# Step count of the mix generator in the vector program, interleaved with the edge-attention loop

A Trainium2 kernel in raw Bass, reviewed for correctness before it was run.

## The reference

~~~python
import numpy as np
import jax
import jax.numpy as jnp
def _softmax(x, axis=-1):
    return jax.nn.softmax(x, axis=axis)
def _gelu(x):
    return jax.nn.gelu(x, approximate=True)
def _silu(x):
    return jax.nn.silu(x)
def _sigmoid(x):
    return jax.nn.sigmoid(x)
def _layernorm(x, axis=-1, eps=1e-05):
    m = jnp.mean(x, axis=axis, keepdims=True)
    v = jnp.var(x, axis=axis, keepdims=True)
    return (x - m) / jnp.sqrt(v + eps)
def _scatter_add(tgt, idx, src, axis=0):
    return tgt.at[idx].add(src)
def _segment_sum(src, seg, n):
    return jax.ops.segment_sum(src, seg, n)
kernel_name = 'mk_gps_d1_gnn_r8_71651f'
def setup_inputs(seed: int=0):
    np.random.seed(seed)
    _w = jnp.asarray
    def _rec_inputs():
        import jax
        import jax.numpy as jnp
        _gk = jax.random.key(seed)
        x = -8.776e-05 + 1 * jax.random.normal(jax.random.fold_in(_gk, 1), (6250, 256), jnp.float32)
        src = jax.random.randint(jax.random.fold_in(_gk, 2), (100000,), 0, 6250, jnp.int32)
        dst = jnp.minimum((6250 * jax.random.uniform(jax.random.fold_in(_gk, 3), (100000,)) ** 2.0).astype(jnp.int32), 49999)
        _o = jnp.argsort(dst, stable=True)
        src = src[_o]
        dst = dst[_o]
        edge_type_8 = jax.random.randint(jax.random.fold_in(_gk, 12), (100000,), 0, 8, jnp.int32)
        node_type_4 = jax.random.randint(jax.random.fold_in(_gk, 13), (6250,), 0, 4, jnp.int32)
        return (x, src, dst, edge_type_8, node_type_4)
    x, src, dst, edge_type_8, node_type_4 = _rec_inputs()
    def _L0_gnn_setup():
        import jax, jax.numpy as jnp
        import numpy as np
        N_NODES = 2500
        N_EDGES = 40000
        IN_DIM = 256
        OUT_DIM = 256
        N_HEADS = 4
        D_K = OUT_DIM // N_HEADS
        N_NTYPES = 4
        N_RELS = 8
        SQRT_DK = float(np.sqrt(D_K))
        def _typed_matmul(x, W, node_type):
            all_t = jnp.einsum('ni,tio->tno', x, W)
            return all_t[node_type, jnp.arange(x.shape[0])]
        key = jax.random.key(seed)
        ks = jax.random.split(key, 12)
        xav = lambda k, shape, fan: jax.random.normal(k, shape, jnp.float32) * (1.0 / np.sqrt(fan))
        return {'h': jax.random.normal(ks[0], (N_NODES, IN_DIM), jnp.float32), 'k_linears': xav(ks[1], (N_NTYPES, IN_DIM, OUT_DIM), IN_DIM), 'q_linears': xav(ks[2], (N_NTYPES, IN_DIM, OUT_DIM), IN_DIM), 'v_linears': xav(ks[3], (N_NTYPES, IN_DIM, OUT_DIM), IN_DIM), 'a_linears': xav(ks[4], (N_NTYPES, OUT_DIM, OUT_DIM), OUT_DIM), 'relation_att': xav(ks[5], (N_RELS, N_HEADS, D_K, D_K), D_K), 'relation_msg': xav(ks[6], (N_RELS, N_HEADS, D_K, D_K), D_K), 'relation_pri': jnp.ones((N_RELS, N_HEADS), jnp.float32), 'skip': jnp.ones((N_NTYPES,), jnp.float32), 'node_type': jax.random.randint(ks[7], (N_NODES,), 0, N_NTYPES), 'etype': jnp.sort(jax.random.randint(ks[8], (N_EDGES,), 0, N_RELS)), 'row_idx': jax.random.randint(ks[9], (N_EDGES,), 0, N_NODES), 'col_idx': jax.random.randint(ks[10], (N_EDGES,), 0, N_NODES)}
    _L0_gnn_all = _L0_gnn_setup()
    _L0_gnn_in = {k: v for k, v in _L0_gnn_all.items() if k in ('k_linears', 'q_linears', 'v_linears', 'a_linears', 'relation_att', 'relation_msg', 'relation_pri', 'skip')}
    del _L0_gnn_all
    def _L0_mix_setup():
        import jax, jax.numpy as jnp
        import numpy as np
        NHEAD = 8
        ATT_EPS = 1e-06
        LN_EPS = 1e-05
        def _layernorm(x, g, b):
            mu = jnp.mean(x, axis=-1, keepdims=True)
            var = jnp.mean(jnp.square(x - mu), axis=-1, keepdims=True)
            return (x - mu) * jax.lax.rsqrt(var + LN_EPS) * g + b
        key = jax.random.key(seed)
        ks = jax.random.split(key, 7)
        N, L, C = (4, 2048, 256)
        s = 1.0 / np.sqrt(C)
        return {'x': jax.random.normal(ks[0], (N, L, C), jnp.float32), 'Wq': jax.random.normal(ks[1], (C, C), jnp.float32) * s, 'Wk': jax.random.normal(ks[2], (C, C), jnp.float32) * s, 'Wv': jax.random.normal(ks[3], (C, C), jnp.float32) * s, 'Wm': jax.random.normal(ks[4], (C, C), jnp.float32) * s, 'W1': jax.random.normal(ks[5], (2 * C, 2 * C), jnp.float32) * (1.0 / np.sqrt(2 * C)), 'W2': jax.random.normal(ks[6], (2 * C, C), jnp.float32) * (1.0 / np.sqrt(2 * C)), 'g1': jnp.ones((C,), jnp.float32), 'b1': jnp.zeros((C,), jnp.float32), 'g2': jnp.ones((C,), jnp.float32), 'b2': jnp.zeros((C,), jnp.float32)}
    _L0_mix_all = _L0_mix_setup()
    _L0_mix_in = {k: v for k, v in _L0_mix_all.items() if k in ('Wq', 'Wk', 'Wv', 'Wm', 'W1', 'W2', 'g1', 'b1', 'g2', 'b2')}
    del _L0_mix_all
    def _L0_ffn_setup():
        import jax, jax.numpy as jnp
        import numpy as np
        B, S, D = (8, 512, 256)
        H = 4 * D
        CAPACITY = 0.5
        key = jax.random.key(seed)
        ks = jax.random.split(key, 6)
        x = jax.random.normal(ks[0], (B, S, D), dtype=jnp.float32)
        attention_mask = jnp.zeros((B, 1, 1, S), dtype=jnp.float32)
        wr = jax.random.normal(ks[1], (D, 1), dtype=jnp.float32) * 0.02
        br = jnp.zeros((1,), dtype=jnp.float32)
        w1 = jax.random.normal(ks[2], (D, H), dtype=jnp.float32) * 0.02
        b1 = jnp.zeros((H,), dtype=jnp.float32)
        w2 = jax.random.normal(ks[3], (H, D), dtype=jnp.float32) * 0.02
        b2 = jnp.zeros((D,), dtype=jnp.float32)
        return {'x': x, 'attention_mask': attention_mask, 'wr': wr, 'br': br, 'w1': w1, 'b1': b1, 'w2': w2, 'b2': b2}
    _L0_ffn_all = _L0_ffn_setup()
    _L0_ffn_in = {k: v for k, v in _L0_ffn_all.items() if k in ('attention_mask', 'wr', 'br', 'w1', 'b1', 'w2', 'b2')}
    del _L0_ffn_all
    return {'x': x, 'src': src, 'dst': dst, 'edge_type_8': edge_type_8, 'node_type_4': node_type_4, 'L0_gnn_k_linears': _L0_gnn_in['k_linears'], 'L0_gnn_q_linears': _L0_gnn_in['q_linears'], 'L0_gnn_v_linears': _L0_gnn_in['v_linears'], 'L0_gnn_a_linears': _L0_gnn_in['a_linears'], 'L0_gnn_relation_att': _L0_gnn_in['relation_att'], 'L0_gnn_relation_msg': _L0_gnn_in['relation_msg'], 'L0_gnn_relation_pri': _L0_gnn_in['relation_pri'], 'L0_gnn_skip': _L0_gnn_in['skip'], 'L0_mix_Wq': _L0_mix_in['Wq'], 'L0_mix_Wk': _L0_mix_in['Wk'], 'L0_mix_Wv': _L0_mix_in['Wv'], 'L0_mix_Wm': _L0_mix_in['Wm'], 'L0_mix_W1': _L0_mix_in['W1'], 'L0_mix_W2': _L0_mix_in['W2'], 'L0_mix_g1': _L0_mix_in['g1'], 'L0_mix_b1': _L0_mix_in['b1'], 'L0_mix_g2': _L0_mix_in['g2'], 'L0_mix_b2': _L0_mix_in['b2'], 'L0_ffn_attention_mask': _L0_ffn_in['attention_mask'], 'L0_ffn_wr': _L0_ffn_in['wr'], 'L0_ffn_br': _L0_ffn_in['br'], 'L0_ffn_w1': _L0_ffn_in['w1'], 'L0_ffn_b1': _L0_ffn_in['b1'], 'L0_ffn_w2': _L0_ffn_in['w2'], 'L0_ffn_b2': _L0_ffn_in['b2']}
def reference(x, src, dst, edge_type_8, node_type_4, L0_gnn_k_linears, L0_gnn_q_linears, L0_gnn_v_linears, L0_gnn_a_linears, L0_gnn_relation_att, L0_gnn_relation_msg, L0_gnn_relation_pri, L0_gnn_skip, L0_mix_Wq, L0_mix_Wk, L0_mix_Wv, L0_mix_Wm, L0_mix_W1, L0_mix_W2, L0_mix_g1, L0_mix_b1, L0_mix_g2, L0_mix_b2, L0_ffn_attention_mask, L0_ffn_wr, L0_ffn_br, L0_ffn_w1, L0_ffn_b1, L0_ffn_w2, L0_ffn_b2):
    import jax
    import jax.numpy as jnp
    def _L0_gnn_ref(h, k_linears, q_linears, v_linears, a_linears, relation_att, relation_msg, relation_pri, skip, node_type, etype, row_idx, col_idx):
        import jax, jax.numpy as jnp
        import numpy as np
        N_NODES = 2500
        N_EDGES = 40000
        IN_DIM = 256
        OUT_DIM = 256
        N_HEADS = 4
        D_K = OUT_DIM // N_HEADS
        N_NTYPES = 4
        N_RELS = 8
        SQRT_DK = float(np.sqrt(D_K))
        def _typed_matmul(x, W, node_type):
            all_t = jnp.einsum('ni,tio->tno', x, W)
            return all_t[node_type, jnp.arange(x.shape[0])]
        n = h.shape[0]
        k = _typed_matmul(h, k_linears, node_type).reshape(n, N_HEADS, D_K)
        q = _typed_matmul(h, q_linears, node_type).reshape(n, N_HEADS, D_K)
        v = _typed_matmul(h, v_linears, node_type).reshape(n, N_HEADS, D_K)
        q_att = jnp.einsum('nhd,rhde->rnhe', q, relation_att)
        v_msg = jnp.einsum('nhd,rhde->rnhe', v, relation_msg)
        aw_q_edge = q_att[etype, col_idx]
        msg_edge = v_msg[etype, row_idx]
        attn_score = jnp.sum(aw_q_edge * k[row_idx], axis=-1)
        score = attn_score * (relation_pri[etype] / SQRT_DK)
        m = jax.ops.segment_max(score, col_idx, num_segments=n)
        ex = jnp.exp(score - m[col_idx])
        denom = jax.ops.segment_sum(ex, col_idx, num_segments=n)
        alpha = ex / denom[col_idx]
        agg = jax.ops.segment_sum(alpha[..., None] * msg_edge, col_idx, num_segments=n)
        agg = agg.reshape(n, OUT_DIM)
        out = _typed_matmul(agg, a_linears, node_type)
        out = jax.nn.sigmoid(skip)[node_type][:, None] * out
        return out
    def _L0_mix_ref(x, Wq, Wk, Wv, Wm, W1, W2, g1, b1, g2, b2):
        import jax, jax.numpy as jnp
        import numpy as np
        NHEAD = 8
        ATT_EPS = 1e-06
        LN_EPS = 1e-05
        def _layernorm(x, g, b):
            mu = jnp.mean(x, axis=-1, keepdims=True)
            var = jnp.mean(jnp.square(x - mu), axis=-1, keepdims=True)
            return (x - mu) * jax.lax.rsqrt(var + LN_EPS) * g + b
        N, L, C = x.shape
        H = NHEAD
        D = C // H
        q = (x @ Wq).reshape(N, L, H, D)
        k = (x @ Wk).reshape(N, L, H, D)
        v = (x @ Wv).reshape(N, L, H, D)
        Q = jax.nn.elu(q) + 1.0
        K = jax.nn.elu(k) + 1.0
        v = v / L
        KV = jnp.einsum('nshd,nshv->nhdv', K, v)
        Z = 1.0 / (jnp.einsum('nlhd,nhd->nlh', Q, K.sum(axis=1)) + ATT_EPS)
        msg = jnp.einsum('nlhd,nhdv,nlh->nlhv', Q, KV, Z) * L
        msg = msg.reshape(N, L, C) @ Wm
        msg = _layernorm(msg, g1, b1)
        h = jnp.concatenate([x, msg], axis=-1) @ W1
        h = jax.nn.relu(h) @ W2
        msg = _layernorm(h, g2, b2)
        return x + msg
    def _L0_ffn_ref(x, attention_mask, wr, br, w1, b1, w2, b2):
        import jax, jax.numpy as jnp
        import numpy as np
        B, S, D = (8, 512, 256)
        H = 4 * D
        CAPACITY = 0.5
        b, s, d = x.shape
        weights = (jnp.einsum('bsd,do->bso', x, wr) + br)[..., 0]
        k = max(1, int(CAPACITY * s))
        kk = k - 1 if k > 1 else 1
        _, idx = jax.lax.top_k(weights, k)
        sel_idx = idx[:, :kk]
        sel = jnp.take_along_axis(x, sel_idx[:, :, None], axis=1)
        h = jax.nn.gelu(jnp.einsum('bkd,dh->bkh', sel, w1) + b1)
        y = jnp.einsum('bkh,hd->bkd', h, w2) + b2
        w_sel = jnp.take_along_axis(weights, sel_idx, axis=1)
        y = y * w_sel[..., None]
        batch_idx = jnp.arange(b)[:, None]
        processed = jnp.zeros_like(x).at[batch_idx, sel_idx].set(y)
        return processed + x
    xn = _layernorm(x, axis=-1)
    x = x + _L0_gnn_ref(xn, L0_gnn_k_linears, L0_gnn_q_linears, L0_gnn_v_linears, L0_gnn_a_linears, L0_gnn_relation_att, L0_gnn_relation_msg, L0_gnn_relation_pri, L0_gnn_skip, node_type_4, edge_type_8, src, dst) + _L0_mix_ref(xn[None], L0_mix_Wq, L0_mix_Wk, L0_mix_Wv, L0_mix_Wm, L0_mix_W1, L0_mix_W2, L0_mix_g1, L0_mix_b1, L0_mix_g2, L0_mix_b2)[0]
    x = x + _L0_ffn_ref(_layernorm(x, axis=-1)[None], L0_ffn_attention_mask, L0_ffn_wr, L0_ffn_br, L0_ffn_w1, L0_ffn_b1, L0_ffn_w2, L0_ffn_b2)[0]
    return x
_drawn_inputs = setup_inputs
def setup_inputs(seed=0):
    import zlib
    import numpy as np
    out = dict(_drawn_inputs(seed))
    spreads = {'L0_gnn_relation_pri': (1.0, 0.6),
     'L0_gnn_skip': (1.0, 0.6),
     'L0_mix_g1': (1.0, 0.2),
     'L0_mix_b1': (0.0, 0.268),
     'L0_mix_g2': (1.0, 0.2),
     'L0_mix_b2': (0.0, 0.1),
     'L0_ffn_b1': (0.0, 0.8),
     'L0_ffn_b2': (0.0, 0.8)}
    factors = {'L0_ffn_wr': 7.318, 'L0_ffn_w1': 8.0, 'L0_ffn_w2': 7.966}
    for name, (base, spread) in spreads.items():
        noise = np.random.default_rng([zlib.crc32(name.encode()), seed]).standard_normal(out[name].shape)
        drawn = base * np.exp(spread * noise) if base else spread * noise
        out[name] = jnp.asarray(drawn.astype(out[name].dtype))
    for name, factor in factors.items():
        out[name] = (out[name] * factor).astype(out[name].dtype)
    return out
~~~

## The kernel before

This version deadlocked:

~~~text
DeadlockException: Deadlock detected!
simulate(): machine quiescent with 29 timeline(s) still parked — deadlock:
  core 0 I-14715: parked on SemWait { wait: SyncWait { sync_type: semaphore, id: 106, ant_name: Some("bank6_full"), wait_mode: sem_ge_imm, wait_value: Some(63), wait_reg: None }, receive_overhead_ns: 4 }
  core 0 I-19690: parked on SemWait { wait: SyncWait { sync_type: semaphore, id: 106, ant_name: Some("bank6_full"), wait_mode: sem_ge_imm, wait_value: Some(62), wait_reg: None }, receive_overhead_ns: 7 }
  core 0 I-19692: parked on DeviceAcquire { device: Engine { engine: DVE, component: WAIT_STAGE }, role: OTHER, parts: DeviceParts { mask: 65535, mode: 0 } }
  core 0 I-19694: parked on DeviceAcquire { device: Engine { engine: DVE, component: WAIT_STAGE }, role: OTHER, parts: DeviceParts { mask: 65535, mode: 0 } }
  core 0 I-19695: parked on DeviceAcquire { device: Engine { engine: DVE, component: WAIT_STAGE }, role: OTHER, parts: DeviceParts { mask: 65535, mode: 0 } }
  core 0 I-19697: parked on DeviceAcquire { device: Engine { engine: DVE, component: WAIT_STAGE }, role: OTHER, parts: DeviceParts { mask: 65535, mode: 0 } }
  core 0 I-19699: parked on DeviceAcquire { device: Engine { engine: DVE, component: WAIT_STAGE }, role: OTHER, parts: DeviceParts { mask: 65535, mode: 0 } }
  core 0 I-19701: parked on DeviceAcquire { device: Engine { engine: DVE, component: WAIT_STAGE }, role: OTHER, parts: DeviceParts { mask: 65535, mode: 0 } }
[cut]
~~~

Parts that the change does not touch are left out, as marked.

~~~python
import numpy as np
import concourse.bass as bass
from concourse import mybir
f32, i32, i16, bf16 = mybir.dt.float32, mybir.dt.int32, mybir.dt.int16, mybir.dt.bfloat16
ALU = mybir.AluOpType
ACT = mybir.ActivationFunctionType
AX = mybir.AxisListType
PEENG, DVEENG, POOLENG, SPENG = mybir.EngineType.PE, mybir.EngineType.DVE, mybir.EngineType.Pool, mybir.EngineType.SP
P = 128
N, E, C = 6250, 100000, 256
NT = -(-N // P)
NP = NT * P
LAST = N - (NT - 1) * P
GT = 4
NG = -(-NT // GT)
CC = C // P
H, DK = 4, 64
R, T = 8, 4
MT = 2
MG = -(-NT // MT)
MIX_STEPS, MIX_DELAY = 1.3, 10
WINDOW_TILE, TURN_TILE, FLAG_TILE = 5, 8, 16
NTS = (N + T * (P - 1)) // P
KQV, KV = 3 * C, 2 * C
CH = 256
HALF = CH // P
NCH = E // CH + (1 if E % CH else 0) + NT - 1
GC = 8
SG = -(-NCH // GC)
NPAIR = SG * GC // 2
PG = GC // 2
ROWS = GC * HALF
SLOTS = ROWS + 2
WEIGH_LAG, SUM_LAG, ADD_LAG = 5, 6, 7
CG = -(-NCH // P)
NCP = CG * P
EP, EF = 125, 800
EPAD = E + 3 * P
EALL = 1 + EPAD
BIG = 1e30
LN_EPS, ATT_EPS = 1e-5, 1e-6
FF = 4 * C
FC = FF // P
KK = int(0.5 * N) - 1
KT = -(-KK // P)
KLAST = KK - (KT - 1) * P
KG = -(-KT // GT)
AW = C + H
HM = 32
HC = P // HM
VX = P + 1
NX, NGX, NKQV, NZ, INV_RING = 3, 4, 3, 3, 7
NR, NRB, NQ3, NFR = 16, 3, 3, 3
NX1, NMA, NY = 3, 3, 3
RADIX = 16
# ... lines 56 to 60 left out
class Psum:
    def __init__(self, nc):
        self.bank = [nc.alloc_psum_tensor(f"bank{i}", [P, 512], f32) for i in range(8)]
        self.full = [nc.alloc_semaphore(f"bank{i}_full") for i in range(8)]
        self.empty = [nc.alloc_semaphore(f"bank{i}_empty") for i in range(8)]
# ... lines 66 to 76 left out
class DmaRing:
    def __init__(self, nc, name, n, parts=1):
        self.sems, self.parts = [nc.alloc_semaphore(f"{name}{i}") for i in range(n)], parts
# ... lines 80 to 94 left out
def sort_edges(nc, d_dst, d_row, d_sorted, d_place, d_total, room, iota_row, iota_p, unsorted):
    G = nc.gpsimd
    BLOCKS = -(-E // P)
    NODES = NP + P
    NF = NODES // P
    work, dma = nc.alloc_semaphore("sort_work"), nc.alloc_semaphore("sort_dma")
# ... lines 101 to 176 left out
def build(nc, x, src, dst, etype, ntype, kW, qW, vW, aW, att, msg, pri, skip, mWq, mWk, mWv, mWm,
          mW1, mW2, g1, b1, g2, b2, wr, br, fw1, fb1, fw2, fb2, out):
    V, A, G, TE, S = nc.vector, nc.scalar, nc.gpsimd, nc.tensor, nc.sync
    d_dst = nc.dram_tensor("edge_dst", (EALL, 1), f32)
    d_row = nc.dram_tensor("edge_row", (EALL, 1), f32)
    d_sorted = [nc.dram_tensor("sorted_" + q, (EPAD, 1), f32) for q in ("dst", "row")]
    d_place = nc.dram_tensor("next_place", (NP + P, 1), f32)
    d_total = nc.dram_tensor("block_total", (P, 1), f32)
    d_rel = nc.dram_tensor("chunk_rel", (NCP, CH), bf16)
    d_brk = nc.dram_tensor("chunk_breaks", (NCP, HALF * 3 * P), bf16)
    d_link = nc.dram_tensor("row_links", (3, NCP * HALF), f32)
    d_off = nc.dram_tensor("chunk_off", (2, NCP), i16)
    d_base = nc.dram_tensor("base", (NP, C), f32)
    d_xn = nc.dram_tensor("xn", (NP, C), f32)
    d_xT = nc.dram_tensor("xT", (CC, P, NP), f32)
    d_kv = nc.dram_tensor("kv", (NP + NTS * P, KV), f32)
    d_q3 = nc.dram_tensor("q_parts", (NP + NTS * P, 3 * C), bf16)
    d_tab = nc.dram_tensor("table", (NP * R, KV), f32)
    d_pair = nc.dram_tensor("xl_and_sum", (NP, 2 * C), f32)
    ARENA, E_SIZE = 53200, 5400
    arena = nc.alloc_sbuf_tensor("arena", [P, ARENA], f32)
# ... lines 198 to 214 left out
    KVX = view(room(CC * (P + HC)), CC * (P + HC), "p (c n) -> p c n", c=CC)
# ... lines 216 to 253 left out
    W = [view(lo + c * T * KQV, T * KQV) for c in range(CC)]; lo += CC * T * KQV
# ... lines 255 to 261 left out
    BD = [view(lo + i * CC * R * DK, CC * R * DK, "p (c r n) -> p c r n", c=CC, r=R) for i in range(2)]; lo += 2 * CC * R * DK
    zin = [view(lo + i * KV, KV) for i in range(NZ)]; lo += NZ * KV
    zT = [view(lo + i * KV, KV, "p (m n) -> p m n", m=4) for i in range(2)]; lo += 2 * KV
    WKV = view(lo, CC * 2 * C, "p (c n) -> p c n", c=CC); lo += CC * 2 * C
# ... lines 266 to 302 left out
    WIN = CH + 2
# ... lines 304 to 312 left out
    WQ = view(lo, CC * C, "p (c n) -> p c n", c=CC); lo += CC * C
    WM = view(lo, CC * C, "p (c n) -> p c n", c=CC); lo += CC * C
# ... lines 315 to 317 left out
    MW = MT * P
    xTs = [view(lo + i * CC * MW, CC * MW, "p (c n) -> p c n", c=CC) for i in range(2)]; lo += 2 * CC * MW
    QT = view(lo, CC * MW, "p (c n) -> p c n", c=CC); lo += CC * MW
    QE = view(lo, CC * MW, "p (c n) -> p c n", c=CC); lo += CC * MW
# ... lines 322 to 362 left out
    MA = [view(lo + i * CC * T * P, CC * T * P, "p (t c n) -> p t c n", t=T, c=CC) for i in range(NMA)]; lo += NMA * CC * T * P
# ... lines 364 to 373 left out
    PRO, TAB, ALL = (0, 1, 2, 3, 4), (0, 1, 2, 3, 4, 5, 6, 7), (0, 1, 2, 3, 4, 5, 6, 7)
    QB, SB, GB, BG = (0, 1), (2, 3), (4, 5), (6, 7)
    KV_ACC, INV = (5, 6), 7
    C_A, C_L, C_IN, C_EX, C_F = P, P + H * SLOTS, P + 2 * H * SLOTS, P + 2 * H * SLOTS + 2, P + 2 * H * SLOTS + 2 + H * ROWS
    def sem(name):
        return nc.alloc_semaphore(name)
# ... lines 380 to 411 left out
    N_WIN = 2 * CG
    N_ATT = CC * 2 * 2
    LAST_TAB = (NT - 2, NT - 1)
# ... lines 415 to 1034 left out
    def vector_program():
# ... lines 1036 to 1186 left out
        V.wait_ge(inv_used, NT)
        V.wait_ge(numbers, 4)
        t = step(V.tensor_scalar(w_off, bank[7][:, 0:NTS], -1.0, None, ALU.add))
        V.wait_ge(dve_step, t)
        t = step(V.scalar_tensor_tensor(out=w_cmp, in0=w_off, scalar=0.0, in1=own_row, op0=ALU.is_lt, op1=ALU.mult))
        V.wait_ge(dve_step, t)
        t = step(V.tensor_tensor(out=w_off, in0=w_off, in1=w_cmp, op=ALU.add))
        V.wait_ge(dve_step, t)
        V.tensor_copy(node_i, w_off).then_inc(slots_known, 1)
        V.tensor_scalar(from_i, w_off, float(N), None, ALU.min).then_inc(slots_known, 1)
        V.wait_ge(kv_acc, NT)
        V.wait_ge(mix_cleared, 1)
        for c in range(CC):
            V.scalar_tensor_tensor(out=KVX[:, c, 0:P], in0=bank[KV_ACC[c]][:, 0:P], scalar=1.0 / N, in1=bmask, op0=ALU.mult, op1=ALU.mult)
            ins = V.tensor_scalar(KVX[:, c, P:], bmask[:, ::HM], bank[KV_ACC[c]][:, P:VX], None, ALU.mult)
        ins.then_inc(kvx_ready, 1)
        V.wait_ge(att_in, 16 * N_ATT)
        for c in range(CC):
            for r0 in range(0, R, 4):
                b, k = psum.at("att", c, r0)
                V.wait_ge(full[b], k)
                for r in range(r0, r0 + 4):
                    for h2 in range(2):
                        half = slice(h2 * DK, (h2 + 1) * DK)
                        lo_ = (r - r0) * P + h2 * DK
                        ins = V.tensor_scalar(BD[0][half, c, r, :], bank[b][half, lo_:lo_ + DK],
                                              priP[half, c, r:r + 1], float(1.0 / np.sqrt(DK)), ALU.mult, ALU.mult)
                ins.then_inc(empty[b], 1)
        V.wait_ge(base_summed, NG)
        for g in (NG - 2, NG - 1):
            V.wait_ge(xn_out.sem(g), xn_out.done(g))
        for g in range(NG - NX, NG):
            V.wait_ge(base_out.sem(g), base_out.done(g))
        V.memset(nxt_i, 2 ** 24).then_inc(edge_room, 1)
        V.wait_ge(edges_in, 16 * 4)
        V.tensor_copy(nxt, nxt_i)
        V.tensor_copy(ed, ed_i).then_inc(edge_rows, 1)
        V.wait_ge(edge_rows, 1)
        V.tensor_tensor(out=junk[:, 0:EF - 1], in0=ed[:, 1:EF], in1=ed[:, 0:EF - 1], op=ALU.is_lt)
        t = step(V.tensor_tensor(out=junk[:, EF - 1:EF], in0=nxt, in1=ed[:, EF - 1:EF], op=ALU.is_lt))
        V.wait_ge(dve_step, t)
        t_cnt_ = step(V.tensor_reduce(cnt[:, NT:NT + 1], junk, AX.X, ALU.add))
        V.scalar_tensor_tensor(out=ed_i.bitcast(f32), in0=es_i, scalar=float(R), in1=et_i, op0=ALU.mult, op1=ALU.add).then_inc(edge_rows, 1)
        V.memset(padv[:, 0:3], float(4 * NP)).then_inc(edge_room, 1)
        V.memset(padv[:, 3:6], 0.0).then_inc(edge_room, 1)
        V.memset(padv[:, 6:7], -1.0).then_inc(edge_room, 1)
        def q_lowest(s):
            V.wait_ge(q_mid, s + 1)
            V.tensor_tensor(out=q3[s % NKQV][:, 2, :], in0=q_rest[s % 2], in1=q3[s % NKQV][:, 1, :], op=ALU.subtract).then_inc(q_low, 1)
        for s in range(NTS):
            if s < NT:
                V.wait_ge(dve_step, t_cnt_)
                ins = V.tensor_scalar(junk, ed, float(P * (s + 1)), None, ALU.is_lt, ALU.add, accum_out=cnt[:, s:s + 1])
                if s < NT - 1:
                    t_cnt_ = step(ins)
                else:
                    ins.then_inc(edge_rows, 1)
            V.wait_ge(q_high, s + 1)
            b, k = psum.at("kqv", s, 1)
            if s >= 2:
                V.wait_ge(q_low, s - 1)
            V.tensor_tensor(out=q_rest[s % 2], in0=bank[b][:, 0:C], in1=q3[s % NKQV][:, 0, :], op=ALU.subtract).then_inc(empty[b], 1)
            if s:
                q_lowest(s - 1)
        q_lowest(NTS - 1)
        b, k = psum.at("cnt")
        V.wait_ge(full[b], k)
        V.tensor_copy(unsorted, bank[b][:, NT:NT + 1]).then_inc(chunks_known, 1)
        V.tensor_copy(edge_end, bank[b][:, 0:NT]).then_inc(empty[b], 1)
        V.wait_ge(empty[b], k)
        V.tensor_copy(n_edge[:, 0:1], edge_end[:, 0:1])
        t = step(V.tensor_tensor(out=n_edge[:, 1:NT], in0=edge_end[:, 1:NT], in1=edge_end[:, 0:NT - 1], op=ALU.subtract))
        V.wait_ge(dve_step, t)
        t = step(V.tensor_scalar(nci, n_edge, float(CH - 1), None, ALU.add))
        V.wait_ge(dve_step, t)
        t = step(V.tensor_scalar(nci, nci, int(np.log2(CH)), None, ALU.arith_shift_right))
        V.wait_ge(dve_step, t)
        t = step(V.tensor_copy(n_chunk, nci))
        V.wait_ge(dve_step, t)
        t = step(V.tensor_tensor_scan(out=chunk_end, data0=n_chunk, data1=n_chunk, initial=0.0, op0=ALU.add, op1=ALU.bypass))
        V.wait_ge(numbers, 5)
        for g in range(CG):
            V.wait_ge(dve_step, t)
            t = step(V.tensor_scalar(cmp_, chunk_end, iota_c[:, g:g + 1], None, ALU.is_le))
            V.wait_ge(dve_step, t)
            t = step(V.tensor_reduce(c_tile[:, g:g + 1], cmp_, AX.X, ALU.add))
            for q, o in ((n_edge, c_e0), (n_chunk, c_c0)):
                V.wait_ge(dve_step, t)
                t = step(V.tensor_tensor(out=pr, in0=cmp_, in1=q, op=ALU.mult))
                V.wait_ge(dve_step, t)
                t = step(V.tensor_reduce(o[:, g:g + 1], pr, AX.X, ALU.add))
        V.wait_ge(dve_step, t)
        t = step(V.tensor_tensor(out=c_c0, in0=iota_c, in1=c_c0, op=ALU.subtract))
        V.wait_ge(dve_step, t)
        t = step(V.tensor_scalar(c_c0, c_c0, float(CH), None, ALU.mult))
        V.wait_ge(dve_step, t)
        V.tensor_scalar(start_i, c_c0, float(E), None, ALU.min).then_inc(chunks_known, 1)
        t = step(V.tensor_scalar(c_tile, c_tile, float(NT - 1), None, ALU.min))
        V.wait_ge(dve_step, t)
        V.tensor_scalar(offs[:, 0, :], c_tile, float(P), None, ALU.mult)
        V.tensor_scalar(offs[:, 1, :], c_tile, float(AW), None, ALU.mult).then_inc(chunks_known, 1)
        t = step(V.tensor_scalar(ctile_p, c_tile, float(P), None, ALU.mult))
        V.wait_ge(win_in, 16 * N_WIN)
        V.wait_ge(dve_step, t)
        for g in range(CG):
            t = step(V.tensor_scalar(drow[:, g, :], drow[:, g, :], ctile_p[:, g:g + 1], float(P), ALU.subtract, ALU.min))
        V.wait_ge(dve_step, t)
        V.tensor_copy(rel_bf, drow[:, :, 1:CH + 1]).then_inc(rel_ready, 1)
        t = step(V.tensor_tensor(out=other, in0=drow[:, :, 1:WIN], in1=drow[:, :, 0:WIN - 1], op=ALU.not_equal))
        V.wait_ge(dve_step, t)
        for j in range(HALF):
            t = step(V.tensor_scalar(brk[:, :, j, 0, :], other[:, :, j * P:(j + 1) * P], -BIG, None, ALU.mult))
        V.wait_ge(dve_step, t)
        for j in range(HALF):
            step(V.memset(brk[:, :, j, 0, 0:1], 0.0))
            t = step(V.memset(brk[:, :, j, 2, P - 1:P], 0.0))
        V.wait_ge(dve_step, t)
        for g in range(CG):
            for j in range(HALF):
                row = brk[:, g, j]
                step(V.tensor_tensor_scan(out=row[:, 1, :], data0=row[:, 0, :], data1=row[:, 0, :], initial=0.0, op0=ALU.min, op1=ALU.min))
                t = step(V.tensor_tensor_scan(out=row[:, 2, 0:P - 1][:, ::-1], data0=row[:, 0, 1:P][:, ::-1], data1=row[:, 0, 1:P][:, ::-1],
                                              initial=0.0, op0=ALU.min, op1=ALU.min))
        V.wait_ge(dve_step, t)
        for j in range(HALF):
            step(V.tensor_scalar(linkP[:, 2, :, j:j + 1], other[:, :, j * P:j * P + 1], -BIG, None, ALU.mult))
            t = step(V.tensor_scalar(linkP[:, 1, :, j:j + 1], other[:, :, (j + 1) * P:(j + 1) * P + 1], -BIG, None, ALU.mult))
        V.wait_ge(dve_step, t)
        t = step(V.tensor_tensor(out=linkP[:, 0], in0=linkP[:, 2], in1=brk[:, :, :, 1, P - 1], op=ALU.min))
        V.tensor_tensor(out=linkP[:, 1], in0=linkP[:, 1], in1=brk[:, :, :, 1, P - 1], op=ALU.min).then_inc(brk_ready, 1)
        V.wait_ge(dve_step, t)
        for o, d_ in ((0, relE), (1, idxE)):
            for g in range(CG):
                b, k = psum.at("edge", o, g)
                V.wait_ge(full[b], k)
                V.tensor_copy(d_[:, g, :, :], bank[b][:, 0:CH].rearrange("p (j c) -> p j c", j=HALF)).then_inc(empty[b], 1)
        V.wait_ge(first_in, 16)
        V.tensor_copy(first_f, first_bf).then_inc(first_ready, 1)
        b, k = psum.at("first")
        V.wait_ge(full[b], k)
        V.tensor_scalar(first_is, bank[b][:, 0:SG], iota_p, None, ALU.is_equal).then_inc(empty[b], 1)
        def normalise(name, g, n):
            b, k = psum.at(name, g)
            V.wait_ge(full[b], k)
            for i in range(n):
                t = step(V.bn_stats(stats[:, i, :], bank[b][:, i * C:(i + 1) * C]))
            V.wait_ge(dve_step, t)
            for i in range(n):
                t = step(V.bn_aggr(mv[:, i, :], stats[:, i, :]))
            V.wait_ge(dve_step, t)
            t = step(V.tensor_scalar(var[:, 0:n], mv[:, 0:n, 1], LN_EPS, None, ALU.add))
            t = rsqrt(var[:, 0:n], rstd[:, 0:n], nt_tmp[:, 0:n], t)
            V.wait_ge(dve_step, t)
            V.scalar_tensor_tensor(out=shift[:, 0:n], in0=mv[:, 0:n, 0], scalar=-1.0, in1=rstd[:, 0:n],
                                   op0=ALU.mult, op1=ALU.mult).then_inc(norm_ready, 1)
        def mix():
            yield
            yield
            V.wait_ge(mixw_in, 16 * 8)
            for g in range(MG):
                n = len(mtiles(g))
                w = n * P
                b, k = psum.at("wq", g)
                V.wait_ge(empty[b], k)
                V.scalar_tensor_tensor(out=QT[:, :, 0:w], in0=QE[:, :, 0:w], scalar=1.0, in1=QT[:, :, 0:w],
                                       op0=ALU.min, op1=ALU.add).then_inc(q_elu, 1)
                yield
                if g:
                    V.wait_ge(mix_base, g)
                for i in range(n):
                    b, k = psum.at("ap", g, i)
                    both = bank[b][:, 0:CC * (P + HC)].rearrange("p (c n) -> p c n", c=CC)
                    V.wait_ge(full[b], k)
                    t = step(V.tensor_scalar(zn[:, i], both[:, :, P:], ATT_EPS, None, ALU.add))
                    V.wait_ge(dve_step, t)
                    t = step(V.reciprocal(zn[:, i], zn[:, i]))
                    V.wait_ge(dve_step, t)
                    for c in range(CC):
                        ins = V.scalar_tensor_tensor(
                            out=xh[:, i, c * P:(c + 1) * P].rearrange("p (h d) -> p h d", h=HC), in0=both[:, c, 0:P].rearrange("p (h d) -> p h d", h=HC),
                            scalar=float(N), in1=zn[:, i, c, :].unsqueeze(2).to_broadcast([P, HC, HM]), op0=ALU.mult, op1=ALU.mult)
                    ins.then_inc(empty[b], 1)
                yield
                yield
                normalise("wm", g, n)
                yield
                yield
                yield
                yield
                yield
                normalise("w2", g, n)
                yield
                b, k = psum.at("w2", g)
                V.wait_ge(empty[b], k)
                V.wait_ge(mbase_in.sem(g), mbase_in.done(g))
                t = step(V.tensor_tensor(out=xh[:, 0:n, :], in0=xh[:, 0:n, :], in1=g2row.unsqueeze(1).to_broadcast([P, n, C]), op=ALU.mult))
                V.wait_ge(dve_step, t)
                t = step(V.tensor_tensor(out=xh[:, 0:n, :], in0=xh[:, 0:n, :], in1=b2row.unsqueeze(1).to_broadcast([P, n, C]), op=ALU.add))
                V.wait_ge(dve_step, t)
                V.tensor_tensor(out=base[g % 2][:, 0:n, :], in0=base[g % 2][:, 0:n, :], in1=xh[:, 0:n, :], op=ALU.add).then_inc(mix_base, 1)
        V.wait_ge(xT_out, 16 * NG)
        for b in GB:
            V.wait_ge(empty[b], psum.at("tables")[b])
            V.memset(bank[b][0:1, C_A:C_A + 2 * H * SLOTS], -BIG)
        for i in LAST_TAB:
            V.wait_ge(tab_out.sem(i), tab_out.done(i))
        for i in range(NFR):
            ins = V.memset(links[i], -BIG)
        V.memset(acc, 0.0).then_inc(acc_cleared, 1)
        V.wait_ge(acc_cleared, 1)
        V.wait_ge(off_in, 16)
        def make_oh(p):
            V.wait_ge(relB_in.sem(p), relB_in.done(p))
            if p >= 2:
                b, k = psum.at("q", 2 * p - 3)
                V.wait_ge(full[b], k)
            V.tensor_scalar(oh[p % 2], relB[p % NRB], iota_p, None, ALU.is_equal).then_inc(oh_made, 1)
        def score(p):
            V.wait_ge(rows_in.sem(p), rows_in.done(p))
            if p:
                V.wait_ge(scored, p)
            for i, c in enumerate((2 * p, 2 * p + 1)):
                b, k = psum.at("q", c)
                V.wait_ge(full[b], k)
                V.tensor_tensor(out=prod[:, i * HALF * C:(i + 1) * HALF * C].rearrange("p (j n) -> p j n", j=HALF),
                                in0=bank[b][:, :].rearrange("p (j n) -> p j n", j=HALF), in1=ring[:, c % NR, :, 0:C], op=ALU.mult).then_inc(empty[b], 1)
                V.wait_ge(empty[b], k)
            g, at_ = divmod(p, PG)
            if at_ == 0 and g >= 2:
                V.wait_ge(rows_turned, g - 1)
            V.tensor_reduce(Sg[g % 2][:, :, 2 * at_:2 * at_ + 2, :].rearrange("p h c j -> p c j h"),
                            prod.rearrange("p (c j h d) -> p c j h d", c=2, j=HALF, h=H), AX.X, ALU.add).then_inc(scored, 1)
        def row_tops(g):
            V.wait_ge(rows_turned, g + 1)
            V.wait_ge(brk_in.sem(g), brk_in.done(g))
            marks, s_ = breaks[g % NFR], bank[GB[g % 2]][0:H * ROWS, 0:P]
            t = step(V.tensor_tensor_scan(out=run, data0=marks[:, 0:P], data1=s_, initial=-BIG, op0=ALU.add, op1=ALU.max))
            V.wait_ge(dve_step, t)
            V.tensor_tensor_scan(out=top_row[g % 2][:, ::-1], data0=marks[:, 1:P + 1][:, ::-1], data1=run[:, ::-1],
                                 initial=-BIG, op0=ALU.add, op1=ALU.max).then_inc(tops_made, 1)
        def chain_rows(g):
            V.wait_ge(ends_turned, g + 1)
            ends, marks = bank[GB[g % 2]][0:1, :], links[g % NFR]
            flat = "p h s -> p (h s)"
            step(V.tensor_tensor_scan(out=runL.rearrange(flat), data0=marks[:, 0].rearrange(flat), data1=ends[:, C_L:C_L + H * SLOTS],
                                      initial=-BIG, op0=ALU.add, op1=ALU.max))
            t = step(V.tensor_tensor_scan(out=runA.rearrange(flat)[:, ::-1], data0=marks[:, 1].rearrange(flat)[:, ::-1],
                                          data1=ends[:, C_A:C_A + H * SLOTS][:, ::-1], initial=-BIG, op0=ALU.add, op1=ALU.max))
            V.wait_ge(dve_step, t)
            from_before, from_behind = carry[g % 2]
            step(V.tensor_tensor(out=from_before, in0=runL[:, :, 0:ROWS], in1=marks[:, 2, :, 1:ROWS + 1], op=ALU.add))
            t = step(V.tensor_tensor(out=from_behind, in0=runA[:, :, 2:SLOTS], in1=marks[:, 2, :, 2:SLOTS], op=ALU.add))
            if g + 1 < SG:
                step(V.tensor_copy(bank[GB[(g + 1) % 2]][0:1, C_L:C_L + H * SLOTS].rearrange("p (h s) -> p h s", h=H)[:, :, 0], runL[:, :, ROWS]))
            V.wait_ge(dve_step, t)
            t = step(V.tensor_tensor(out=top, in0=runA[:, :, 1], in1=from_before[:, :, 0], op=ALU.max))
            V.wait_ge(dve_step, t)
            V.tensor_tensor(out=f_arg[g % 2], in0=from_before[:, :, 0], in1=top, op=ALU.subtract).then_inc(chained, 1)
        def shift_rows(g):
            V.wait_ge(carry_turned, g + 1)
            marks, rows, to = breaks[g % NFR], top_row[g % 2], bank[GB[g % 2]][0:H * ROWS, :]
            t = step(V.scalar_tensor_tensor(out=rows, in0=marks[:, P:2 * P], scalar=to[:, C_IN:C_IN + 1], in1=rows, op0=ALU.add, op1=ALU.max))
            V.wait_ge(dve_step, t)
            t = step(V.scalar_tensor_tensor(out=rows, in0=marks[:, 2 * P:3 * P], scalar=to[:, C_IN + 1:C_IN + 2], in1=rows, op0=ALU.add, op1=ALU.max))
            V.wait_ge(dve_step, t)
            V.tensor_tensor(out=ex_row[g % 2], in0=to[:, 0:P], in1=rows, op=ALU.subtract).then_inc(shifted, 1)
        def weigh(p):
            if p >= 2:
                b, k = psum.at("sum", 2 * p - 3)
                V.wait_ge(full[b], k)
            g, c = divmod(2 * p, P)
            V.tensor_tensor(out=so[p % 2].rearrange("p c j n -> p (c j) n"), in0=iota_row.unsqueeze(1).to_broadcast([P, 2 * HALF, P]),
                            in1=relE[:, g, :, c:c + 2].rearrange("p j c -> p c j").unsqueeze(3).to_broadcast([P, 2, HALF, P]), op=ALU.is_equal)
            V.wait_ge(ex_put, p // PG + 1)
            rows = ring_pair(p)[:, :, 0, :]
            for i in range(2):
                seg = rows[:, i, C:KV].rearrange("p (h d) -> p h d", h=H)
                ins = V.tensor_tensor(out=seg, in0=seg, in1=rows[:, i, EX0:C].unsqueeze(2).to_broadcast([P, H, DK]), op=ALU.mult)
            ins.then_inc(weighed, 1)
        def add_chunks(p):
            nonlocal a_at
            g, at_ = divmod(p, PG)
            if at_ == 0:
                _, a_at = nc.values_load_multi_w_load_instructions(
                    offr[0:1, NCP + 2 * p:NCP + 2 * p + GC], engines=[DVEENG], min_val=0, max_val=(NT - 1) * AW,
                    skip_runtime_bounds_check_because="a chunk's tile is below the number of tiles")
                if g:
                    bp, kp = psum.at("sum", 2 * p - 1)
                    V.wait_ge(empty[bp], kp)
                V.wait_ge(scale_made, g + 1)
                sums, den = acc[:, H:][:, bass.ds(a_at[0], C)], acc[:, bass.ds(a_at[0], H)]
                step(V.tensor_tensor(out=sums.rearrange("p (h d) -> p h d", h=H), in0=acc[:, H:][:, bass.ds(a_at[0], C)].rearrange("p (h d) -> p h d", h=H),
                                     in1=scale[g % 2].unsqueeze(2).to_broadcast([P, H, DK]), op=ALU.mult))
                V.tensor_tensor(out=den, in0=acc[:, bass.ds(a_at[0], H)], in1=scale[g % 2], op=ALU.mult).then_inc(acc_scaled, 1)
                V.wait_ge(acc_scaled, g + 1)
            for c in (2 * p, 2 * p + 1):
                b, k = psum.at("sum", c)
                V.wait_ge(full[b], k)
                if c:
                    bp, kp = psum.at("sum", c - 1)
                    V.wait_ge(empty[bp], kp)
                o = acc[:, bass.ds(a_at[c % GC], AW)]
                V.tensor_tensor(out=o, in0=acc[:, bass.ds(a_at[c % GC], AW)], in1=bank[b][:, 0:AW], op=ALU.add).then_inc(empty[b], 1)
        a_at = None
        work = Credit(mix())
        make_oh(0)
        make_oh(1)
        for p in range(NPAIR + ADD_LAG):
            g, at_ = divmod(p, PG)
            if p >= ADD_LAG:
                add_chunks(p - ADD_LAG)
            if p < NPAIR:
                score(p)
            if p + 2 < NPAIR:
                make_oh(p + 2)
            if at_ == 0 and 1 <= g <= SG:
                row_tops(g - 1)
            if at_ == 1 and 1 <= g <= SG:
                shift_rows(g - 1)
            if WEIGH_LAG <= p < NPAIR + WEIGH_LAG:
                weigh(p - WEIGH_LAG)
            if at_ == 0 and 1 <= g <= SG:
                chain_rows(g - 1)
            work.advance(MIX_STEPS)
        work.finish()
        b, k = psum.at("sum", 2 * NPAIR - 1)
        V.wait_ge(empty[b], k)
        V.wait_ge(mix_base, MG)
        def average(g):
            ts = tiles_of(g)
            n = len(ts)
            t = step(V.tensor_scalar(rden[:, 0:n, :], accv[:, ts[0]:ts[0] + n, 0:H], 0.5, None, ALU.max))
            V.wait_ge(dve_step, t)
            t = step(V.reciprocal(rden[:, 0:n, :], rden[:, 0:n, :]))
            V.wait_ge(dve_step, t)
            if g >= 2:
                b, k = psum.at("ag", tiles_of(g - 2)[-1])
                V.wait_ge(full[b], k)
            for i4 in range(n):
                ins = V.tensor_tensor(out=ag[g % 2][:, i4, :].rearrange("p (h d) -> p h d", h=H),
                                      in0=accv[:, ts[i4], H:AW].rearrange("p (h d) -> p h d", h=H),
                                      in1=rden[:, i4, :].unsqueeze(2).to_broadcast([P, H, DK]), op=ALU.mult)
            ins.then_inc(averaged, 1)
        def split_types(tile):
            g, i4 = divmod(tile, GT)
            s = tile % NMA
            b, k = psum.at("ag", tile)
            V.wait_ge(empty[b], k)
            V.wait_ge(nt2_in.sem(g), nt2_in.done(g))
            if tile >= NMA:
                bm, km = psum.at("a", tile - NMA)
                V.wait_ge(full[bm], km)
            for ty in range(T):
                ins = V.scalar_tensor_tensor(
                    out=MA[s][:, ty, :, :], in0=ntr2[g % 2][:, i4 * P:(i4 + 1) * P].unsqueeze(1).to_broadcast([P, CC, P]), scalar=float(ty),
                    in1=aT[s], op0=ALU.is_equal, op1=ALU.mult)
            ins.then_inc(masked, 1)
        def router_weight(o, rows):
            V.wait_ge(router_in, 32)
            for i, r_ in enumerate(rows):
                t = step(V.scalar_tensor_tensor(out=wr_prod, in0=r_, scalar=1.0, in1=wrrow, op0=ALU.mult, op1=ALU.mult, accum_out=o[:, i:i + 1]))
                V.wait_ge(dve_step, t)
            return V.tensor_scalar(o, o, brP, None, ALU.add)
        def finish_group(g):
            ts = tiles_of(g)
            n, s = len(ts), g % 2
            xb = x1[g % NX1]
            b, k = psum.at("a", ts[-1])
            V.wait_ge(empty[b], k)
            for i in range(n):
                t = step(V.bn_stats(stats[:, i, :], xb[:, i, :]))
            V.wait_ge(dve_step, t)
            for i in range(n):
                t = step(V.bn_aggr(mv[:, i, :], stats[:, i, :]))
            V.wait_ge(dve_step, t)
            t = step(V.tensor_scalar(var[:, 0:n], mv[:, 0:n, 1], LN_EPS, None, ALU.add))
            yield
            if g:
                V.wait_ge(xl_ready, through(g - 1))
            t = rsqrt(var[:, 0:n], rstd[:, 0:n], nt_tmp[:, 0:n], t)
            V.wait_ge(dve_step, t)
            V.scalar_tensor_tensor(out=shift[:, 0:n], in0=mv[:, 0:n, 0], scalar=-1.0, in1=rstd[:, 0:n],
                                   op0=ALU.mult, op1=ALU.mult).then_inc(x1_stats, 1)
            yield
            V.wait_ge(xl_ready, through(g))
            router_weight(wS[:, ts[0]:ts[0] + n], [pair[s][:, i4, 0:C] for i4 in range(n)]).then_inc(weights_done, 1)
            yield
        g_last = NG - 1
        V.memset(ntr2[g_last % 2][:, LAST:P], 0) if g_last < 2 else None
        average(0)
        split_types(0)
        split_types(1)
        finishing = iter(())
        for g in range(NG):
            for i4, tile in enumerate(tiles_of(g)):
                if i4 == 1 and g + 1 < NG:
                    average(g + 1)
                if tile + 2 < NT:
                    if (tile + 2) == NT - 1:
                        V.wait_ge(masked, NT - 1 - GT)
                        t = step(V.memset(ntr2[(NG - 1) % 2][:, LAST:P], 0))
# ... lines 1588 to 2008 left out
_INS = ["x", "src", "dst", "edge_type_8", "node_type_4", "L0_gnn_k_linears", "L0_gnn_q_linears", "L0_gnn_v_linears",
# ... lines 2010 to 2012 left out
def kernel(**inputs):
# ... lines 2014 to 2018 left out
    for name in _INS:
        a = _np.ascontiguousarray(inputs[name])
        arrays["in_" + name] = a
        args.append(nc.dram_tensor("in_" + name, a.shape, mybir.dt.from_np(a.dtype), kind="ExternalInput").ap())
    o = nc.dram_tensor("out_x", (N, C), f32, kind="ExternalOutput").ap()
# ... lines 2024 to 2027 left out
~~~

## The change

The dense mix branch runs as a generator inside the edge loop, and `work.advance(MIX_STEPS)` moves it forward by a share of steps per chunk pair. The change makes each trip over a mix group end with its own step boundary, so that the closing residual add and the next group's `q_elu` fall in separate steps. The aim is to keep the Vector engine's mix schedule level with the other engines' and to remove the deadlock.

~~~diff
--- before.py
+++ after.py
@@ -1383,8 +1383,9 @@
                 V.wait_ge(dve_step, t)
                 t = step(V.tensor_tensor(out=xh[:, 0:n, :], in0=xh[:, 0:n, :], in1=b2row.unsqueeze(1).to_broadcast([P, n, C]), op=ALU.add))
                 V.wait_ge(dve_step, t)
                 V.tensor_tensor(out=base[g % 2][:, 0:n, :], in0=base[g % 2][:, 0:n, :], in1=xh[:, 0:n, :], op=ALU.add).then_inc(mix_base, 1)
+                yield
         V.wait_ge(xT_out, 16 * NG)
         for b in GB:
             V.wait_ge(empty[b], psum.at("tables")[b])
             V.memset(bank[b][0:1, C_A:C_A + 2 * H * SLOTS], -BIG)
~~~

## The check

The check is the build for the chip, then a run in the instruction-level simulator with its race detector on. The run must end, and the outputs must be finite and agree with the reference within bounds. The ways it can end:

A. it passes
B. a data race: two accesses to the same memory (SBUF, PSUM or DRAM) that nothing orders, a PSUM bank conflict among them
C. a semaphore race: a wait that different increments can meet, or an increment or clear that is not ordered with a wait and can change what the wait sees
D. deadlock or hang: instructions wait on each other for ever, whether the build finds the cycle, the simulator stops, or the run times out
E. NaN or inf turns up in an output or on the way
F. wrong values: finite, but they differ from the reference by more than the check allows
G. a read of memory that was never written or still holds another tile's data, or an access out of bounds
H. the build refuses the kernel: no space, an operand or instruction that the hardware rules do not allow, or a check of the builder such as low-precision accumulation
I. the chip stops the program with an error

## The review, before the run

**What the edit changes.** A `yield` emits no instruction. It only moves later mix instructions to later places among the edge instructions of the in-order DVE stream. Apart from the running `dve_step` counts, no wait value, increment, address or operand changes. The risk is therefore a cycle between in-order streams, then anything that relied on the old interleaving.

**Counting steps.**
- N=6250 gives NT=49 and MG=25. NCH=391+48=439, SG=55 and NPAIR=220, so the loop runs 227 times.
- Before, DVE took 2 leading yields and 9 per trip: `q_elu` at step 9g+2, `ap` at 9g+3, `wm` at 9g+5, `w2` at 9g+10, final add at 9g+11. The next `q_elu` shared the final add's step.
- After, the period is 10 and the total is 252 steps.
- 227·1.3 is about 295 steps. A start delay of ten steps still leaves about 285, and `work.finish()` drains any rest.

**Reading the old deadlock.**
- The parked DVE ids 19690, 19692, 19694, 19695, 19697, 19699, 19701 fit the `ap` block if each preceding wait takes one id. That block is tensor_scalar, reciprocal, two scalar_tensor_tensor, then the same again for the second tile.
- `normalise` would show two adjacent `bn_stats` first, so DVE is probably waiting for PE's `ap(g,0)` in bank 6.
- The other waiter, on `bank6_full` 63, fits a consumer of the next bank-6 use in the same trip. PE is then the late party in mix work, held by edge work.

**Why drift closes a cycle.**
- At the end of iteration p, DVE has emitted `score(p)` and `make_oh(p+2)`.
- PE's `q` matmuls use the two QB banks, which `score` empties. PE can therefore run at most about one iteration past DVE, which is about 1.3 mix steps at most.
- With DVE at period 9 and PE at 10, DVE gains one step per trip and exhausts that slack around trip 2.

**Does 10 match the hidden programs?**
- DVE reads `w2` at step 10 and starts two steps in. If PE issues `wq` at step 0 and `w2` at step 9 or 10 in one sequential generator, a PE period of 9 is hard to fit.
- A period of 10 fits `wq` at 0, `w2` at 9 and a closing yield.
- A PE or ACT period of 11 would leave a drift of one per trip and a later deadlock. Those generators are not shown, so this is the least trusted place.
- If the periods match, every trip repeats trip 0's alignment, apart from the 1.3 phase. The old version evidently got through that alignment if it stopped in a later trip.

**Buffers.**
- `xh`: `V.wait_ge(mix_base, g)` orders the previous final add before the overwrite. Safe.
- `QT`/`QE`: DVE waits for `empty` of `wq` before the in-place ELU. Unchanged.
- `stats`, `mv`, `rstd`, `shift`: reuse for `w2` follows `full` of `w2`, which depends on the earlier normalised output. The final add waits for `empty` of `w2` before the next trip. Safe.
- `base[g % 2]`: guarded by `mbase_in` and released by `mix_base`. The increment count stays at 25, matching `V.wait_ge(mix_base, MG)`.
- `zn` is private to DVE, with `dve_step` waits between dependent operations.
- PSUM: mix appears to keep to BG banks 6 and 7. The lookup by name (`psum.at`) does not depend on DVE emission order. The matmul issue order, and so the has_written behaviour described in the Trainium skill's "PSUM — Partial Sum Buffer" page, is untouched.
- `dve_step`: each `t` is taken at emission and DVE is in order, so moving blocks keeps every wait behind its own increment.

**Numerics and build.** Operands, shapes and dtypes are unchanged, and the old version built and ran into the mix phase. Everything after the deadlock point was unreached in that run, so a latent value or race fault there cannot be excluded.

Chances: A 57%, B 6%, C 3%, D 23%, E 2%, F 6%, G 2%, H 0.5%, I 0.5%.

Forecast: A

## The result

The version gave wrong values.

~~~text
output 0 (6250, 256): relative error 2.438e-01 (under 2e-2 is asked for); farthest at (4649, 54): -31.096750259399414 for 34.24308395385742
~~~

## The repair

A later version passed the same check. Against the failing version:

~~~diff
--- before.py
+++ after.py
@@ -1274,18 +1274,20 @@
                 V.wait_ge(dve_step, t)
                 t = step(V.tensor_tensor(out=pr, in0=cmp_, in1=q, op=ALU.mult))
                 V.wait_ge(dve_step, t)
                 t = step(V.tensor_reduce(o[:, g:g + 1], pr, AX.X, ALU.add))
         V.wait_ge(dve_step, t)
         t = step(V.tensor_tensor(out=c_c0, in0=iota_c, in1=c_c0, op=ALU.subtract))
         V.wait_ge(dve_step, t)
         t = step(V.tensor_scalar(c_c0, c_c0, float(CH), None, ALU.mult))
         V.wait_ge(dve_step, t)
+        t = step(V.tensor_tensor(out=c_c0, in0=c_c0, in1=c_e0, op=ALU.add))
+        V.wait_ge(dve_step, t)
         V.tensor_scalar(start_i, c_c0, float(E), None, ALU.min).then_inc(chunks_known, 1)
         t = step(V.tensor_scalar(c_tile, c_tile, float(NT - 1), None, ALU.min))
         V.wait_ge(dve_step, t)
         V.tensor_scalar(offs[:, 0, :], c_tile, float(P), None, ALU.mult)
         V.tensor_scalar(offs[:, 1, :], c_tile, float(AW), None, ALU.mult).then_inc(chunks_known, 1)
         t = step(V.tensor_scalar(ctile_p, c_tile, float(P), None, ALU.mult))
         V.wait_ge(win_in, 16 * N_WIN)
         V.wait_ge(dve_step, t)
         for g in range(CG):
~~~

## Why

**The fault.** The start of each edge chunk lacks the first edge of its tile. It sits in the chunk bookkeeping of `vector_program`, outside the edit.

The loop `for q, o in ((n_edge, c_e0), (n_chunk, c_c0)):` builds two sums for each chunk over the tiles that end before it. `c_e0` is the number of edges in those tiles, and `c_c0` is the number of their chunks. Two lines then turn `c_c0` into an offset inside the tile:

- `V.tensor_tensor(out=c_c0, in0=iota_c, in1=c_c0, op=ALU.subtract)` gives the chunk's number within its tile.
- `V.tensor_scalar(c_c0, c_c0, float(CH), None, ALU.mult)` gives the edge offset within the tile.

The next use is `V.tensor_scalar(start_i, c_c0, float(E), None, ALU.min)`. A place in the sorted edge list is `c_e0` plus that offset, and in the failing version no printed line reads `c_e0`.

**The arithmetic.** Edges are sorted by `dst`, which is drawn as 6250·u². Tile 0 (`dst` below 128) therefore expects about 100000·sqrt(128/6250), or 14311 edges. There `c_e0` is 0 and the starts are right.

Tile 1 expects about 5928 edges in 24 chunks. They start at 0 to 5888 and end by 6144, so they lie wholly inside tile 0's edges. Later tiles expect fewer edges still.

The reported row 4649 is in tile 36, since 4649 = 36·128 + 41. That tile expects about 1184 edges, so 5 chunks start at 0 to 1024. They should start near 85,900.

**How the wrong value comes about.** `drow` has the tile's base `ctile_p` subtracted. For tile 36 the edges in the window have `dst` somewhere in 0 to 127, so the relative numbers lie between -4608 and -4481. `oh` and `so` are built by `ALU.is_equal` against `iota_p` and `iota_row`. If those hold 0 to 127, nothing matches.

The weighted sums and denominators of tiles 1 to 48 would then stay at zero. `average` clamps the denominator with `0.5, None, ALU.max`, so 0 · 2 = 0, with no NaN. On that reading all nodes but the first 128 lose the attention term. The feed-forward branch then starts from the wrong `x`. The result is finite and wrong, as the message says.

**Why this run showed it.** The start arithmetic stands before the edge loop and is the same in the version that deadlocked. That run stopped without an output comparison. The added `yield` let the run end, and the old error became visible.

**The repair.** `V.tensor_tensor(out=c_c0, in0=c_c0, in1=c_e0, op=ALU.add)` cures it by making the start a global edge number. The added `V.wait_ge(dve_step, t)` orders that write before the read into `start_i`. It keeps the new step sound but is not what corrects the value. The clamp to `E` now has meaning too: chunks past the last real one start at `E`. Nothing else differs, so the `yield` stays and has no part in the wrong values.

**Not settled.** The code that loads the windows from `start_i` and makes the iotas is left out, so their use is inferred from names and from the repair. Why element (4649, 54) has the opposite sign is not shown. A missing attention term, a changed router weight or a changed top-k choice would all fit.

## On a chip

Yes. The start values are wrong by plain arithmetic in correctly ordered instructions, so a chip would compute the same wrong starts and should return finite wrong outputs; nothing in this fault raises an error. This rests on the kernel's code; no run on a chip is shown.

## The review in hindsight

The review says of numerics: "Operands, shapes and dtypes are unchanged, and the old version built and ran into the mix phase." The sentence is true, but with F at 6% the review in effect took unchanged code that had executed as code with right values. A run that deadlocks compares no output, so nothing printed had vouched for a single number of the earlier version.

It did allow for a latent fault, but placed it wrongly: "Everything after the deadlock point was unreached in that run, so a latent value or race fault there cannot be excluded." The fault lay before that point, in instructions that had already run.

The printed code was enough to suspect it, though a left-out line could have read `c_e0`. `c_e0` is written by the loop over `((n_edge, c_e0), (n_chunk, c_c0))` and read by no printed line. The clamp `float(E)` is a second sign. Without `c_e0` a start reaches about 14,000 for real chunks and at most (511 − 391)·256 = 30,720 for padding, so a clamp at 100,000 never acts. Working the first chunk of tile 1 by hand gives a start of 0, which is tile 0's first edge.

The review's main conclusion on the edit held: the run ended, and the passing version keeps the `yield`. The periods it supposed for the hidden programs are not confirmed by anything printed.

## What to carry to other kernels

When the version before a change deadlocked, that run has compared none of its values with the reference, including those computed long before the stall. Review the arithmetic of the whole printed kernel, not only what the change moves. Look for quantities that are computed and never read, and for clamps that can never act. Work one index by hand for the second tile, because the first tile's base is zero and hides a missing offset.
